# A change to a kernel

A Trainium2 kernel in raw Bass. Each change is traced through the code before it is run; then its result is given, and at the end why.

## The inputs

From the reference program:

~~~python
kernel_name = 'mk_conv_preact_d4_conv_nhwc16_r4_50ad56'
~~~

The reference program's inputs, by name, type and shape:

~~~text
x: float32 [4, 128, 128, 16]
L0_conv_h0: float32 [16, 16, 1, 1]
L0_conv_numerators: float32 [4, 16, 16, 8, 8]
L0_conv_denumerator: float32 [16, 16, 8, 8]
L1_conv_Wq: float32 [8, 8, 16, 4096]
L1_conv_bq: float32 [4096]
L1_conv_Wk: float32 [8, 8, 16, 4096]
L1_conv_bk: float32 [4096]
L1_conv_Wv: float32 [8, 8, 16, 4096]
L1_conv_bv: float32 [4096]
L1_conv_ln_scale: float32 [16]
L1_conv_ln_bias: float32 [16]
L1_conv_Wout: float32 [8, 8, 64, 1024]
L1_conv_bout: float32 [1024]
L2_conv_filters: float32 [3, 3, 16, 16]
L2_conv_bias: float32 [16]
L3_conv_h0: float32 [16, 16, 1, 1]
L3_conv_numerators: float32 [4, 16, 16, 8, 8]
L3_conv_denumerator: float32 [16, 16, 8, 8]
~~~

## The kernel

This version passes the check below. Parts that the changes do not touch are left out, as marked.

~~~python
from contextlib import ExitStack
import numpy as np
import concourse.bass as bass
from concourse import mybir
ALU = mybir.AluOpType
ACT = mybir.ActivationFunctionType
AX = mybir.AxisListType
F32 = mybir.dt.float32
def allocators(nc, ctx, prefix):
    sems = []
    def clear():
        nc.clear_and_free_semaphores(sems)
        nc.all_engine_barrier()
    ctx.callback(clear)
    def sb(name, shape, dt=F32):
        return ctx.enter_context(nc.sbuf_tensor(prefix + name, shape, dt))
    def ps(name, shape):
        return ctx.enter_context(nc.psum_tensor(prefix + name, shape, F32))
    def sem(name):
        sems.append(nc.alloc_semaphore(name=prefix + name))
        return sems[-1]
    return sb, ps, sem
L, FW, B, C = 128, 64, 4, 16
LAGS = 4
HALF = L // 2
# ... lines 26 to 65 left out
    for par in range(2):
# ... lines 67 to 75 left out
def patch_tables():
# ... lines 77 to 88 left out
    for n, m in enumerate((q, k)):
        for d in range(2):
            two[n, 0, 64 * d:64 * d + 64, d] = m
    pix, grp = np.arange(128) % 64, np.arange(128) % 16 // 2
# ... lines 93 to 99 stand in the diff
def split_high(eng, out, src):
    return eng.activation(out, src, ACT.Copy)
def split_low(eng, out, src, high):
    return eng.tensor_tensor(out, src, high.bitcast(F32), ALU.subtract)
# ... lines 104 to 106 left out
    return pe.matmul(out, w[1], x[0], start=False, stop=last)
def store_filters(eng, scratch, stage, stored, pair, jp, piece):
# ... lines 109 to 115 stand in the diff
    LAG_GROUPS = {1: range(0, 3), 2: range(3, 6), 3: range(6, 8)}
    SLOT_UNITS = {4: range(0, 3), 5: range(3, 6), 6: range(6, 9), 7: range(9, 12), 8: range(12, 16)}
    LAST = 3
    KB, PIECES = L // 8, 8
    with ExitStack() as ctx:
        sb, ps, sem = allocators(nc, ctx, "f_")
        taps_ab = sb("taps_ab", [65, UNITS, 2, PAIRS])
        taps_q = sb("taps_q", [65, 17, 128])
        taps_p = sb("taps_p", [128, 2, L])
# ... lines 125 to 131 stand in the diff
                                      for n in range(4))
# ... lines 133 to 139 stand in the diff
        h0s = early[0:65, 896:1408].rearrange("p (y i j) -> p y i j", y=2, i=C)
        h0_taps = early[0:65, 1408:1920].rearrange("p (u n) -> p u n", u=UNITS)
        ab = ps("ab", [128, 16, 2, 2, PAIRS])
        ring = [ps(f"ring{k}", [128, 512]) for k in range(4)]
        raw_in, consts_in, h0_in = sem("raw_in"), sem("consts_in"), sem("h0_in")
        taps_in, chunk_ready, rows_ready = sem("taps_in"), sem("chunk_ready"), sem("rows_ready")
        turned, turned_out, edges_set, taps_ready = sem("turned"), sem("turned_out"), sem("edges_set"), sem("taps_ready")
# ... lines 147 to 151 left out
        tables_in, stats_ready = sem("tables_in"), sem("stats_ready")
        image_in = [sem(f"image_in{b}") for b in range(B)]
        block = ctx.enter_context(nc.Block())
# ... lines 155 to 172 left out
        def _(sp):
            for layer in range(2):
                for ab_ in range(2):
                    src = io[("den", "num")[ab_] + str(layer)].rearrange("(t a) b p q -> t (a b) (p q)", t=2)
                    for t in range(2):
                        sp.dma_start(raw[:, layer * 4 + ab_ * 2 + t, :], src[t]).then_inc(raw_in, 16)
            sp.dma_start(ident, const["ident"]).then_inc(raw_in, 16)
            sp.dma_start(inv_h[:], const["inv_h"]).then_inc(consts_in, 16)
            sp.dma_start(respread_raw[:], const["respread"]).then_inc(consts_in, 16)
            for layer in range(2):
                h0 = io[f"h0{layer}"].rearrange("i j a b -> (a b) (i j)")
                sp.dma_start(h0s[:, layer], h0.broadcast_to([65, 256])).then_inc(h0_in, 16)
            sp.dma_start(taps_q[:], const["taps_q"].rearrange("k (b m) -> k b m", b=17)).then_inc(taps_in, 16)
            sp.dma_start(taps_p[:], const["taps_p"].rearrange("k (o n) -> k o n", o=2)).then_inc(taps_in, 16)
# ... lines 187 to 192 stand in the diff
                store_filters(sp, scratch, stage, stored, pair, jp, piece)
# ... lines 194 to 200 left out
            for piece in range(PIECES):
                store(UNITS // 2 - 1, 0, piece)
# ... lines 203 to 209 stand in the diff
            mm.then_inc(chunk_ready, 1)
        def second_axis(q, octet):
# ... lines 212 to 214 left out
            for part in range(2):
                if octet < SETS - 1:
                    for r in range(4):
                        mm = nc.tensor.matmul(ab[:, 4 * r:4 * r + 4, part], taps_p[32 * r:32 * r + 32, part],
                                              rows[32 * r:32 * r + 32, 4 * octet:4 * octet + 4], start=True, stop=True)
                else:
                    mm = nc.tensor.matmul(ab[:, 0, part], taps_p[0:32, part], rows[0:32, 16], start=True, stop=True)
# ... lines 222 to 400 left out
            def reciprocal(q, blk):
                if blk >= NB:
                    return
                n, f, s = q * NB + blk, width(blk), blk % DEEP
                dve.wait_ge(mag_ready, n + 1)
                nc.vector.reciprocal(rec[:, s, 0:f], mag[:, s, 0:f]).then_inc(rec_ready, 1)
# ... lines 407 to 468 left out
KB, RING, NEAR = L // 2 // LAGS, 4, 11
EVEN, ODD, SUM = range(3)
EARLY = 2
def filter_tensor(nc, name):
    return nc.sbuf_tensor(name, [128, RING, 3, C, 2, 4 * KB], F32)
def image_stats(nc, image, stats, b):
    for g in range(8):
# ... lines 476 to 482 stand in the diff
def sum_filters(eng, filt, k):
    even, odd, both = (filt[0:64, k, phase, :, :, 0:4 * NEAR] for phase in range(3))
    return eng.tensor_tensor(both, even, odd, ALU.add)
def filters_of(filt, k, phases, lower, column, first):
    some = filt[64 * lower:64 * lower + 64, k, phases, :, column, 0:4 * (NEAR if phases.start == SUM else KB)]
    if first:
        return some.rearrange("p h j (n s) -> p (h j) n s", s=4)[:, :, :, 1:4]
    return some.rearrange("p h j n -> p (h j) n")
# ... lines 491 to 497 stand in the diff
    POINTS, HALVES_DONE = 11, 6
    SPREAD = (0, 1, 2, 3, 5, 6, 7, 8)
    LAST_PAIR, FETCH_AT = 7, 5
    LAST_BATCH = RING * (N_BATCHES - 1)
# ... lines 502 to 507 stand in the diff
        if i % 3 == 2:
            ROW_ORDER.append((1, i // 3))
    ROW_ORDER += [(1, i) for i in range(C // 3, C)]
    LAST_EVEN = max(v for v, (par, i) in enumerate(ROW_ORDER) if par == 0)
    FIRST_LOAD_AT = LAST_EVEN + 3
# ... lines 513 to 519 stand in the diff
        dev = sb("dev", [128, 32, 2])
        spread = sb("spread", [128, 32, 2])
        mean = sb("mean", [128, 32])
# ... lines 523 to 528 stand in the diff
        rows = shifted[:, RING - 1]
        cols = spare[:].rearrange("p a r n -> p (a r n)").rearrange("p (i b h) -> p i b h", i=C, b=B)
        total = spare[:, 0].rearrange("p r n -> p (r n)").rearrange("p (k m t) -> p k m t", k=RING, t=HALF)
        out = spare[:, 1].rearrange("p r n -> p (r n)")[:, 0:RING * B * L].rearrange("p (k b t q) -> p k b t q", k=RING, b=B, q=2)
        prod = filt[:].rearrange("p k h j c n -> p (k h j c n)")[:, 0:2 * C * B * L].rearrange("p (o j n) -> p o j n", o=2, j=C)
        acc = [[ps(f"acc{k}{phase}", [128, 2 * B, HALF]) for phase in range(3)] for k in range(2)]
        direct = [ps(f"direct{k}", [128, B, L]) for k in range(2)]
        turn = [a[:].rearrange("p (b g) t -> p b (g t)", b=B) for a in (*acc[0], acc[1][2])]
        freq = [acc[1][k][:].rearrange("p (b g) t -> p b (g t)", b=B) for k in range(2)]
        tot = direct[1][:].rearrange("p b f -> p (b f)")[:, 0:64]
        img = [a[:].rearrange("p (j g) t -> p j (g t)", j=4) for a in (*acc[0], *acc[1])] + [a[:] for a in direct]
        zeroed = sem("zeroed")
        sum_ready, mean_ready, dev_ready, sq_ready = sem("sum_ready"), sem("mean_ready"), sem("dev_ready"), sem("sq_ready")
        spread_ready, var_ready, std_ready, rstd_ready = sem("spread_ready"), sem("var_ready"), sem("std_ready"), sem("rstd_ready")
# ... lines 543 to 547 left out
        filt_summed, rows_summed, turned, edge_set = (sem(n) for n in ("filt_summed", "rows_summed", "turned", "edge_set"))
        progress, odd_out, both_ready, parted, acc_out = (sem(n) for n in ("progress", "odd_out", "both_ready", "parted", "acc_out"))
# ... lines 550 to 556 stand in the diff
            return v > LAST_EVEN and v % 2 == 1
        def store_rows(eng, v, par, i, c):
            eng.dma_start(scratch["spectrum"][c, i, par * FW:(par + 1) * FW],
                          rows[FW * c:FW * (c + 1), v % 4].rearrange("p b q t -> p (b q t)")).then_inc(rows_stored[v % 4], 16)
        def load_rows(eng, g, k, s):
            at = scratch["spectrum"].rearrange("c i s n -> (c i) (s n)")[:, 4 * B * ROW * g + B * ROW * s:4 * B * ROW * g + B * ROW * (s + 1)]
            eng.dma_start(shifted[:, k, s].rearrange("p b q t -> p (b q t)")[:, 0:RUN],
                          bass.AP(tensor=at.tensor, offset=at.offset + 1, ap=[[L * B * ROW, 2 * C], [1, LAGS], [1, RUN]])).then_inc(rows_in[k], 16)
# ... lines 565 to 573 left out
        def _(sp):
# ... lines 575 to 617 left out
            for place, pieces in enumerate((range(0, 12), range(12, 24), range(24, 32))):
                for m in pieces:
                    sp.wait_ge(progress, POINTS * (LAST_BATCH + 1 + place) + max(0, m - pieces[0] - 1))
# ... lines 621 to 623 left out
            for c in range(2):
                at = slice(4 * (LAST_BATCH - GROUPS // 2), FW - 4)
                sp.dma_start(prod[FW * c + at.start:FW * c + at.stop, 1], scratch["products"][FW + at.start:FW + at.stop, :, c]).then_inc(late_in, 16)
            sp.wait_ge(acc_out, GROUPS)
# ... lines 628 to 633 stand in the diff
                if i >= 4:
                    pe.wait_ge(cols_ready, i - 3)
                for b in range(B):
                    mm = nc.tensor.transpose(turn[i % 4][:, b], image[:, b, :, i], ident[:])
                mm.then_inc(turn_ready, 1)
            nc.tensor.matmul(tot.rearrange("p (n s) -> p n s", s=2), average[:],
                             stats[:].rearrange("p n (s k) -> p n s k", k=3)[:, :, :, 1], start=True, stop=True).then_inc(sum_ready, 1)
# ... lines 641 to 676 left out
            def group(n, k):
# ... lines 678 to 691 left out
                if g:
                    pe.wait_ge(turned, 2 * g)
                pe.wait_ge(rows_summed, g + 1)
                product(k, SUM)
# ... lines 696 to 705 stand in the diff
            pe.wait_ge(inv_in, 16)
            pe.wait_ge(even_in, 16 * C)
            pe.wait_ge(acc_out, GROUPS - 1)
            for u in range(3):
                back(u, 0)
            pe.wait_ge(acc_out, GROUPS)
            for u in range(3, AHEAD):
                back(u, 0)
            pe.wait_ge(odd_in, 16 * C)
            pe.wait_ge(late_in, 16 * 2)
            pe.wait_ge(last_in, 16 * 8)
# ... lines 717 to 725 stand in the diff
                pool.wait_ge(filt_in[k], 64 * (n + 1))
                sum_filters(nc.gpsimd, filt, k).then_inc(filt_summed, 1)
            for k in range(EARLY):
                sum_of_filters(0, k)
            pool.wait_ge(freq_ready, 2 * C)
            for n in range(N_BATCHES):
                for k in range(RING):
                    if RING * n + k >= EARLY:
                        sum_of_filters(n, k)
# ... lines 735 to 740 stand in the diff
            dve.memset(rows[:, :, :, :, 0:LAGS].rearrange("p k b q t -> p (k b q) t"), 0.0).then_inc(zeroed, 1)
            nc.vector.memset(odd[:, :, :, 0:1], 0.0).then_inc(edge_set, 1)
            sample = stats[:].rearrange("p n (s k) -> p n s k", k=3)
            dve.wait_ge(sum_ready, 1)
            nc.vector.tensor_reduce(mean[:], tot.rearrange("p (n s) -> p n s", s=2), AX.X, ALU.add).then_inc(mean_ready, 1)
            dve.wait_ge(mean_ready, 1)
            nc.vector.tensor_tensor(dev[:], sample[:, :, :, 1], mean[:].unsqueeze(2).broadcast_to([128, 32, 2]),
                                    ALU.subtract).then_inc(dev_ready, 1)
# ... lines 749 to 780 left out
            def finish(n, k):
                dve.wait_ge(progress, POINTS * (RING * n + k + 1))
                dve.wait_ge(both_ready, RING * n + k + 1)
                nc.vector.tensor_tensor(out[:, k, :, :, 1], acc_of(k, SUM), both[:, k % 2], ALU.subtract).then_inc(parted, 1)
                late = out[:, k].rearrange("p b t q -> p b (t q)")[:, :, FAR_AT:]
                dve.wait_ge(parted, RING * n + k + 1)
                nc.vector.tensor_tensor(late, late, direct[k % 2][:, :, 0:FAR], ALU.add).then_inc(acc_out, 1)
            dve.wait_ge(edge_set, 1)
            for n in range(N_BATCHES):
# ... lines 790 to 799 stand in the diff
                stage, stored = staged
                for at in range(4, 8):
                    store_filters(act, scratch, stage, stored, LAST_PAIR, 1, at)
# ... lines 803 to 805 left out
            nc.scalar.activation(std[:], var[:], ACT.Sqrt, bias=eps[:, 0:1]).then_inc(std_ready, 1)
# ... lines 807 to 837 left out
            def store(n, k):
# ... lines 839 to 842 left out
            for g in range(GROUPS):
# ... lines 844 to 846 left out
                if g < GROUPS - 1:
                    store(*divmod(g, RING))
# ... lines 849 to 854 stand in the diff
                    act.dma_start(out_dram[b], image[:, b]).then_inc(out_stored, 16)
                act.wait_ge(out_stored, 16 * B)
PATCHES = 1024
N = 512
def slabs(w):
    return w.rearrange("r s c (d n) -> d (s c) r n", d=8)
def moments_tensors(sb, ps):
    return (sb("average", [128, 128]), sb("eps", [128, 1]), sb("stats", [128, B, 8, 6]), sb("dev", [128, B, 16]),
# ... lines 863 to 958 stand in the diff
    USED_AT = {v: n for n, v in enumerate(USE_ORDER)}
# ... lines 960 to 966 stand in the diff
        bias = [sb(f"bias_{n}", [128, 8, 4]) for n in "qkv"]
        scale_shift = sb("scale_shift", [128, 8, 2])
        bout = sb("bout", [128, 8])
        eps = sb("eps", [128, 1])
# ... lines 971 to 973 left out
        with nc.sbuf_tensor(tag + "spill", [128, SPILLED, N], F32) as spill:
# ... lines 975 to 978 left out
        bank = [ps(f"bank{k}", [128, N]) for k in range(8)]
# ... lines 980 to 984 left out
        xs = raw[:, 1]
# ... lines 986 to 994 left out
        added_up, mean_done, centred, squared, paired, squares_added, var_done, std_ready, inverted = (sem(n) for n in (
            "added_up", "mean_done", "centred", "squared", "paired", "squares_added", "var_done", "std_ready", "inverted"))
        v_done, spilled, normed_ready, affine_ready, used = (sem(n) for n in ("v_done", "spilled", "normed_ready", "affine_ready", "used"))
        out_in = [sem(f"out_in{k}") for k in range(2)]
        out_high, out_low, tile_done, acc_done, summed, stored, rest_in = (sem(n) for n in (
            "out_high", "out_low", "tile_done", "acc_done", "summed", "stored", "rest_in"))
        xs_in, scaled, x_high, x_low = sem("xs_in"), sem("scaled"), sem("x_high"), sem("x_low")
        block = ctx.enter_context(nc.Block())
        @block.sync
        def _(sp):
# ... lines 1005 to 1040 left out
            for half in range(2):
# ... lines 1042 to 1048 left out
                if half == 0:
                    for g in range(2):
                        sp.wait_ge(low[g], STEPS + 6)
                    load_query_or_key(Q, 1, 0)
                    for g in range(2):
                        sp.wait_ge(low[g], STEPS + 7)
                    sp.dma_start(xs, scratch["patches"][1]).then_inc(xs_in, 16)
                for j in range(2, 32):
                    load_out(half, j)
                    if half == 0 and j == 16:
                        sp.wait_ge(x_low, 2)
                        load_query_or_key(K, 1, 0)
                    if j == 31:
                        sp.wait_ge(out_low, 32 * half + 29)
                        sp.dma_start(rest_of_x, scratch["patches"][half]).then_inc(rest_in, 16)
# ... lines 1064 to 1068 left out
        def _(pe):
# ... lines 1070 to 1503 left out
def local_conv(nc, io, image, tables, scratch, const, tag):
    with ExitStack() as ctx:
        sb, ps, sem = allocators(nc, ctx, tag)
        xt = sb("xt", [128, 8, PATCHES])
# ... lines 1508 to 1514 stand in the diff
        edge = sb("edge", [96, B, 16, L])
        res = sb("res", [128, 3, 4, L])
        acc = [ps(f"acc{k}", [128, 4, L]) for k in range(3)]
        turn = [ps(f"turn{k}", [128, 4, 128]) for k in range(3)]
        zeroed, w_in, ident_in, bias_in = sem("zeroed"), sem("w_in"), sem("ident_in"), sem("bias_in")
        edge_in = [sem(f"edge_in{b}") for b in range(B)]
        acc_done, res_ready, turned, moved = sem("acc_done"), sem("res_ready"), sem("turned"), sem("moved")
        xt_in = [sem(f"xt_in{b}") for b in range(B)]
        average_in, stats_ready, step, sum_ready = sem("average_in"), sem("stats_ready"), sem("step"), sem("sum_ready")
        std_ready, normed, border = sem("std_ready"), sem("normed"), sem("border")
        tables_in, image_ready = sem("tables_in"), sem("image_ready")
        sample = stats[:].rearrange("p b r (s k) -> p b (r s) k", k=3)
        block = ctx.enter_context(nc.Block())
        @block.sync
        def _(sp):
            for b in range(B):
                sp.dma_start(xt[:, :, 256 * b:256 * b + 256], scratch["patches"][b // 2][:, :, 256 * (b % 2):256 * (b % 2) + 256]
                             ).then_inc(xt_in[b], 16)
            sp.dma_start(average[:], const["average_groups"]).then_inc(average_in, 16)
            sp.wait_ge(border, 2)
            for b in range(B):
                sp.wait_ge(normed, b + 1)
                for dy in range(3):
                    for side in range(2):
                        rows = padded[16 * 7:128] if side == 0 else padded[0:16]
                        sp.dma_start(edge[32 * dy + 16 * side:32 * dy + 16 * side + 16, b],
                                     rows[:, b, 2 * side:2 * side + 16, dy:dy + L]).then_inc(edge_in[b], 16)
            sp.dma_start(average_2[:], const["average"]).then_inc(tables_in, 16)
            sp.dma_start(fwd_w[:], const["fwd_w"]).then_inc(tables_in, 16)
            sp.wait_ge(tables_in, 32)
        @block.gpsimd
        def _(pool):
            pool.memset(band[:], 0.0)
            pool.memset(cross[:], 0.0).then_inc(zeroed, 1)
            pool.memset(padded[:, :, 0:18:17, :], 0.0).then_inc(border, 1)
            pool.wait_ge(border, 1)
            pool.memset(padded[:, :, :, 0:L + 2:L + 1], 0.0).then_inc(border, 1)
        @block.scalar
        def _(act):
            act.wait_ge(zeroed, 1)
            for s in range(8):
                for dx in range(3):
                    at = s + dx - 1
                    if 0 <= at < 8:
                        act.dma_start(band[C * at:C * at + C, :, C * s:C * s + C],
                                      io["filters3"][:, dx].rearrange("y i j -> i y j")).then_inc(w_in, 16)
            for dy in range(3):
                act.dma_start(cross[32 * dy:32 * dy + 16, 0:C], io["filters3"][dy, 0]).then_inc(w_in, 16)
                act.dma_start(cross[32 * dy + 16:32 * dy + 32, 7 * C:8 * C], io["filters3"][dy, 2]).then_inc(w_in, 16)
            act.dma_start(ident[:], const["ident"]).then_inc(ident_in, 16)
            for s in range(8):
                act.dma_start(bias[C * s:C * s + C, :], io["bias3"].rearrange("(c o) -> c o", o=1)).then_inc(bias_in, 16)
            act.wait_ge(step, 6)
            nc.scalar.activation(std[:], var[:], ACT.Sqrt, bias=eps[:, 0:1]).then_inc(std_ready, 1)
            for t in range(16):
                b, w4 = t // 4, t % 4
                act.wait_ge(turned, t + 1)
                nc.scalar.activation(image[:, b, 32 * w4:32 * w4 + 32, :].rearrange("h w c -> h (w c)"),
                                     turn[t % 3][:].rearrange("h a n -> h (a n)"), ACT.Copy).then_inc(moved, 1)
        @block.tensor
        def _(pe):
            pe.wait_ge(average_in, 16)
            pe.wait_ge(stats_ready, 8 * B)
            nc.tensor.matmul(tot[:], average[:], sample[:, :, :, 1], start=True, stop=True).then_inc(sum_ready, 1)
            pe.wait_ge(step, 5)
            nc.tensor.matmul(tot[:], average[:], spread[:], start=True, stop=True).then_inc(sum_ready, 1)
            pe.wait_ge(border, 2)
            pe.wait_ge(w_in, 16 * 28)
            pe.wait_ge(ident_in, 16)
            def turn_tile(t):
                pe.wait_ge(res_ready, t + 1)
                if t >= 3:
                    pe.wait_ge(moved, t - 2)
                for k in range(4):
                    mm = nc.tensor.transpose(turn[t % 3][:, k], res[:, t % 3, k], ident[:])
                mm.then_inc(turned, 1)
            for t in range(16):
                b, w4 = t // 4, t % 4
                if t >= 3:
                    pe.wait_ge(res_ready, t - 2)
                pe.wait_ge(normed, b + 1)
                for dy in range(3):
                    nc.tensor.matmul(acc[t % 3][:], band[:, dy], padded[:, b, 4 * w4 + 1:4 * w4 + 5, dy:dy + L],
                                     start=dy == 0, stop=False)
                if w4 == 0:
                    pe.wait_ge(edge_in[b], 16 * 6)
                nc.tensor.matmul(acc[t % 3][:], cross[:], edge[:, b, 4 * w4:4 * w4 + 4], start=False, stop=True).then_inc(acc_done, 1)
                if t >= 1:
                    turn_tile(t - 1)
            turn_tile(15)
        @block.vector
        def _(dve):
# ... lines 1607 to 1645 left out
            dve.wait_ge(image_ready, B)
def build(nc, io, const, out):
    scratch = {
        "filters": nc.dram_tensor("filters_dram", (GROUPS, 128, 8, 2, 256), F32, kind="Internal").ap(),
        "spectrum": nc.dram_tensor("spectrum_dram", (2, C, L, B * ROW), F32, kind="Internal").ap(),
        "products": nc.dram_tensor("products_dram", (L, C, 2, B * L), F32, kind="Internal").ap(),
# ... lines 1652 to 1671 stand in the diff
        tables = tables_tensors(sb)
# ... lines 1673 to 1679 stand in the diff
    "L1_conv_ln_scale": "ln_scale", "L1_conv_ln_bias": "ln_bias", "L1_conv_Wout": "Wout", "L1_conv_bout": "bout",
# ... lines 1681 to 1683 left out
def kernel(**inputs):
# ... lines 1685 to 1689 left out
    arrays, io, const = {}, {}, {}
    for name, short in INPUTS.items():
        a = _np.ascontiguousarray(inputs[name])
        arrays[f"in_{name}"] = a
        io[short] = nc.dram_tensor(f"in_{name}", a.shape, _mybir.dt.from_np(a.dtype), kind="ExternalInput").ap()
    for layer in range(2):
# ... lines 1696 to 1699 left out
        const[name] = nc.dram_tensor(f"const_{name}", a.shape, _mybir.dt.float32, kind="ExternalInput").ap()
    out = nc.dram_tensor("out_dram", (4, 128, 128, 16), _mybir.dt.float32, kind="ExternalOutput").ap()
# ... lines 1702 to 1704 left out
~~~

## The check

Each version is built for the chip and then run in the instruction-level simulator with its race detector on. The run must end, and the outputs must be finite and agree with the reference within bounds. A version can fail by a data race, a semaphore race, a deadlock, NaN or inf, wrong values, a read of memory that it has not written, or a refusal by the build. The simulator fills memory that was never written with NaN and refuses most reads of bytes that still belong to an earlier tile.

## Change 1, to the kernel above

~~~diff
--- before.py
+++ after.py
@@ -93,7 +93,7 @@
     return {
         "patch_q": two[0, 0].reshape(128, 256), "patch_k": two[1, 0].reshape(128, 256), "patch_back": back,
         "over_dims": (pix[:, None] == pix) / 16.0, "average_groups": (grp[:, None] == grp) / 256.0,
-        "average": np.full((128, 128), 1 / 256), "ident": np.eye(128),
+        "average": np.full((128, 128), 1 / 256), "ident": np.eye(128), "groups": grp[:, None] == np.arange(8),
     }
 R32 = mybir.dt.float32r
 GROUPS = L // 4
@@ -109,7 +109,7 @@
     n = GROUPS // 8
     return eng.dma_start(scratch["filters"][n * piece:n * piece + n, :, pair, jp].rearrange("g p n -> p g n"),
                          stage[:, jp, n * piece:n * piece + n].rearrange("p g m k s -> p g (m k s)")).then_inc(stored[jp], 16)
-def build_filters(nc, io, image, spare, tables, stage, stored, scratch, const):
+def build_filters(nc, io, image, spare, tables, stage, lags, stored, scratch, const):
     UNITS, PAIRS = 16, 32
     NB, SETS, CHUNKS, DEEP = 9, 5, 4, 3
     CHUNK_AT = {4: 0, 5: 1, 6: 2, 8: 3}
@@ -125,7 +125,7 @@
         rows = sb("rows", [128, 17, 2, PAIRS])
         inv_h = sb("inv_h", [L, 3, L])
         respread = sb("respread", [L, 2, 2 * 128], R32)
-        ident_0, average, fwd_w, stats = tables
+        ident_0, average, fwd_w, stats, groups = tables
         held = image[:].rearrange("p b w c -> p (b w c)")
         size = DEEP * 8 * PAIRS
         den, sq, straight, crossed = (held[:, 2 * size * n:2 * size * (n + 1)].rearrange("p (s f t n) -> p s f t n", s=DEEP, f=8, t=2)
@@ -133,7 +133,6 @@
         mag, rec = (held[:, size * n:size * (n + 1)].rearrange("p (s f n) -> p s f n", s=DEEP, f=8) for n in range(8, 10))
         nyq = sb("nyq", [128, 2, PAIRS])
         spec = spare[:].rearrange("p a r n -> p (a r n)").rearrange("p (k c n f) -> p k c n f", k=2, c=2, n=PAIRS)
-        lags = sb("lags", [128, 2, 2, L // LAGS, C, LAGS], R32)
         early = stage[:].rearrange("p j g m k s -> p (j g m k s)")
         raw = early[:, 0:512].rearrange("p (t n) -> p t n", t=8)
         ident, respread_raw = early[:, 512:640], early[:, 640:896]
@@ -187,6 +186,7 @@
             sp.dma_start(ident_0[:], const["ident"]).then_inc(tables_in, 16)
             sp.dma_start(average[:], const["average"]).then_inc(tables_in, 16)
             sp.dma_start(fwd_w[:], const["fwd_w"]).then_inc(tables_in, 16)
+            sp.dma_start(groups[:], const["groups"]).then_inc(tables_in, 16)
             def store(pair, jp, piece):
                 if piece == 0:
                     sp.wait_ge(far_out, KB * (2 * pair + jp + 1))
@@ -203,7 +203,7 @@
             sp.wait_ge(spec_ready, UNITS)
             for b in range(B):
                 sp.dma_start(image[:, b], io["x"][b]).then_inc(image_in[b], 16)
-            sp.wait_ge(tables_in, 48)
+            sp.wait_ge(tables_in, 64)
         def first_axis(q, c, bank):
             for m, b in enumerate(blocks_of(c)):
                 mm = nc.tensor.matmul(chunk(bank)[:, m], taps_q[:, b], taps_ab[:, q], start=True, stop=True)
@@ -476,7 +476,7 @@
         op = nc.vector.bn_stats(stats[:, 8 * b + g], image[:, b, :, 2 * g:2 * g + 2])
     return op
 def tables_tensors(sb):
-    return sb("ident", [128, 128]), sb("average", [128, 128]), sb("fwd_w", [L, 2, 128]), sb("stats", [128, 32, 6])
+    return sb("ident", [128, 128]), sb("average", [128, 128]), sb("fwd_w", [L, 2, 128]), sb("stats", [128, 32, 6]), sb("groups", [128, 8])
 def load_filters(eng, filt, scratch, layer, g, k, q):
     return eng.dma_start(filt[0:64, k, EVEN:SUM, 4 * q:4 * q + 4].rearrange("p h j c n -> p h (j c n)"),
                          scratch["filters"][g:g + 1, :, 4 * layer + q].rearrange("o (h p) j n -> p (o h) (j n)", h=2))
@@ -491,7 +491,7 @@
 def lower_columns(eng, filt, k, phases, column, first):
     return eng.activation(filters_of(filt, k, phases, 1, column, first), filters_of(filt, k, phases, 0, 1 - column, first), ACT.Copy,
                           scale=1.0 if column else -1.0)
-def filtered_layer(nc, layer, image, tables, staged, spare, filt, scratch, const, out_dram, tag):
+def filtered_layer(nc, io, layer, image, tables, staged, patches, spare, filt, scratch, const, out_dram, tag):
     N_BATCHES = GROUPS // RING
     RUN = B * ROW - LAGS
     FAR_AT, FAR = 2 * LAGS * NEAR, L - 2 * LAGS * NEAR
@@ -502,6 +502,7 @@
     QUARTERS = 4
     UNITS = [(quarter, b) for b in range(B) for quarter in range(QUARTERS)]
     AHEAD = 8
+    PATCH_TILES = {8: (0, 1), 9: (2, 3), 10: (4, 5), 12: (6, 7), 14: (8, 9), 15: (10, 11)}
     ROW_ORDER = []
     for i in range(C):
         ROW_ORDER.append((0, i))
@@ -513,7 +514,7 @@
     TURN_AT = {19: (slice(EVEN, SUM), 0), 22: (slice(EVEN, SUM), 1), 25: (slice(SUM, 3), 0), 28: (slice(SUM, 3), 1)}
     with ExitStack() as ctx:
         sb, ps, sem = allocators(nc, ctx, tag)
-        ident, average, fwd_w, stats = tables
+        ident, average, fwd_w, stats, groups = tables
         inv_w = sb("inv_w", [128, 2, L])
         eps = sb("eps", [128, 1])
         warm = sb("warm", [128, 1])
@@ -523,6 +524,8 @@
         var = sb("var", [128, 32])
         std = sb("std", [128, 32])
         rstd = sb("rstd", [128, 32])
+        with nc.sbuf_tensor(tag + "xt", [128, 8, PATCHES], F32) as xt:
+            pass
         shifted = sb("shifted", [128, RING, 4, B, 2, HALF + LAGS])
         odd = sb("odd", [128, 2, B, 1 + HALF])
         both = sb("both", [128, 2, B, HALF])
@@ -550,7 +553,25 @@
         prod_stored = [sem(f"prod_stored{k}") for k in range(RING)]
         inv_in, even_in, odd_in, late_in, last_in = sem("inv_in"), sem("even_in"), sem("odd_in"), sem("late_in"), sem("last_in")
         done, added, out_stored = sem("done"), sem("added"), sem("out_stored")
+        image_ready, sums_done, means_done, centred, squared, paired, vars_done, roots_done, selected = (sem(n) for n in (
+            "image_ready", "sums_done", "means_done", "centred", "squared", "paired", "vars_done", "roots_done", "selected"))
+        inverted, moments_ready = sem("inverted"), sem("moments_ready")
+        slab_in = [sem(f"slab_in{k}") for k in range(2)]
+        w_high, w_low, tiles, moved, scaled, x_high, x_low = (sem(n) for n in (
+            "w_high", "w_low", "tiles", "moved", "scaled", "x_high", "x_low"))
+        if patches is not None:
+            x, w, norm_mean, norm_rstd, patches_stored = patches
+            bank = [*acc[0], *acc[1], *direct]
+            turn_bank = [bank[(0, 1)[t % 2] if t < 14 else t - 8] for t in range(16)]
+            turn_tile = [a[:].rearrange("p a t -> p (a t)").rearrange("p (k n) -> p k n", k=4) for a in turn_bank]
+            norm_tot = acc[0][2][:].rearrange("p a t -> p (a t)")[:, 0:32]
+            sample_of = [stats[:, 16 * half:16 * half + 16].rearrange("p n (s k) -> p n s k", k=3) for half in range(2)]
+            chosen = sb("chosen", [128, 2, 8])
         block = ctx.enter_context(nc.Block())
+        def place(u):
+            if patches is None or u < 8:
+                return u % 8
+            return 3 + (u - 8) % 5
         def acc_of(k, phase):
             return acc[k % 2][phase][:, 0:B]
         def shared(v):
@@ -628,6 +649,16 @@
             for freq_at in range(2):
                 for c in range(2):
                     move_products(sp, GROUPS - 1, freq_at, c)
+            if patches is not None:
+                sp.dma_start(spare[:, 0], slabs(io["Wq"])[0]).then_inc(slab_in[0], 16)
+                sp.wait_ge(last_in, 16 * 8)
+                sp.dma_start(spare[:, 1], slabs(io["Wk"])[0]).then_inc(slab_in[1], 16)
+                for b in range(B):
+                    sp.wait_ge(moved, 4 * b + 4)
+                    sp.dma_start(scratch["patches"][b // 2][:, :, 256 * (b % 2):256 * (b % 2) + 256],
+                                 xt[:, :, 256 * b:256 * b + 256]).then_inc(patches_stored[b], 16)
+                for b in range(2, 4):
+                    sp.wait_ge(patches_stored[b], 16)
         @block.tensor
         def _(pe):
             def turn_channel(i):
@@ -696,10 +727,26 @@
             for n in range(N_BATCHES):
                 for k in range(RING):
                     group(n, k)
+            def turn_patches(t):
+                if t % 4 == 0:
+                    pe.wait_ge(added, t + 4)
+                if 2 <= t < 14:
+                    pe.wait_ge(moved, t - 1)
+                for k in range(4):
+                    b, ww = (4 * t + k) // 16, (4 * t + k) % 16
+                    mm = nc.tensor.transpose(turn_tile[t][:, k], image[:, b, 8 * ww:8 * ww + 8, :].rearrange("h s c -> h (s c)"), ident[:])
+                mm.then_inc(tiles, 1)
+            def total_means(half):
+                pe.wait_ge(image_ready, 8 * half + 8)
+                nc.tensor.matmul(norm_tot.rearrange("p (n s) -> p n s", s=2), average[:], sample_of[half][:, :, :, 1],
+                                 start=True, stop=True).then_inc(sums_done, 1)
+            def total_spreads(half):
+                pe.wait_ge(paired, half + 1)
+                nc.tensor.matmul(norm_tot, average[:], spread[:, 0:16].rearrange("p n s -> p (n s)"), start=True, stop=True).then_inc(sums_done, 1)
             def back(u, par):
                 quarter, b = UNITS[u]
                 for j in range(4):
-                    mm = nc.tensor.matmul(img[u % 8][:, j], prod[:, par, 4 * quarter + j, L * b:L * b + L], inv_w[:, par],
+                    mm = nc.tensor.matmul(img[place(u)][:, j], prod[:, par, 4 * quarter + j, L * b:L * b + L], inv_w[:, par],
                                           start=par == 0 and j == 0, stop=par == 1 and j == 3)
                 if par == 1:
                     mm.then_inc(done, 1)
@@ -717,9 +764,21 @@
             for u in range(AHEAD):
                 back(u, 1)
             for u in range(AHEAD, len(UNITS)):
-                pe.wait_ge(added, u - AHEAD + 1)
+                pe.wait_ge(added, u - AHEAD + 1 if patches is None else u - 4)
                 back(u, 0)
                 back(u, 1)
+                if patches is not None:
+                    for t in PATCH_TILES.get(u, ()):
+                        turn_patches(t)
+                    if u == 11:
+                        total_means(0)
+                    if u == 13:
+                        total_spreads(0)
+            if patches is not None:
+                for t in range(12, 16):
+                    turn_patches(t)
+                total_means(1)
+                total_spreads(1)
         @block.gpsimd
         def _(pool):
             def sum_of_filters(n, k):
@@ -735,6 +794,10 @@
                     pool.wait_ge(rows_in[k], 64 * (n + 1))
                     at = shifted[:, k].rearrange("p s b q t -> p (s b) q t")
                     nc.gpsimd.tensor_tensor(total[:, k], at[:, :, 0, 0:HALF], at[:, :, 1, 0:HALF], ALU.add).then_inc(rows_summed, 1)
+            if patches is not None:
+                for k in range(2):
+                    pool.wait_ge(w_high, k + 1)
+                    split_low(nc.gpsimd, w[k][:, 1], heads_of(spare[:, k], 0), w[k][:, 0]).then_inc(w_low, 1)
         @block.vector
         def _(dve):
             dve.memset(eps[:], 1e-5)
@@ -790,10 +853,56 @@
                 for k in range(RING):
                     drain(n, k)
                     finish(n, k)
+            def centre_groups(half):
+                dve.wait_ge(sums_done, 2 * half + 1)
+                nc.vector.tensor_reduce(mean[:, 0:16], norm_tot.rearrange("p (n s) -> p n s", s=2), AX.X, ALU.add).then_inc(means_done, 1)
+                dve.wait_ge(means_done, half + 1)
+                nc.vector.tensor_tensor(dev[:, 0:16], sample_of[half][:, :, :, 1], mean[:, 0:16].unsqueeze(2).broadcast_to([128, 16, 2]),
+                                        ALU.subtract).then_inc(centred, 1)
+                dve.wait_ge(centred, half + 1)
+                nc.vector.tensor_tensor(dev[:, 0:16], dev[:, 0:16], dev[:, 0:16], ALU.mult).then_inc(squared, 1)
+                dve.wait_ge(squared, half + 1)
+                nc.vector.scalar_tensor_tensor(out=spread[:, 0:16], in0=sample_of[half][:, :, :, 2], scalar=1.0 / 128, in1=dev[:, 0:16],
+                                               op0=ALU.mult, op1=ALU.add).then_inc(paired, 1)
+                pick_groups(norm_mean[:, 2 * half:2 * half + 2], mean[:, 0:16], 2 * half)
+            def pick_groups(out, values, n):
+                nc.vector.tensor_tensor(chosen[:], values.rearrange("p (b g) -> p b g", b=2),
+                                        groups[:].unsqueeze(1).broadcast_to([128, 2, 8]), ALU.mult).then_inc(selected, 1)
+                dve.wait_ge(selected, n + 1)
+                return nc.vector.tensor_reduce(out, chosen[:], AX.X, ALU.add)
+            def select_groups(half):
+                dve.wait_ge(sums_done, 2 * half + 2)
+                nc.vector.tensor_reduce(var[:, 0:16], norm_tot.rearrange("p (n s) -> p n s", s=2), AX.X, ALU.add).then_inc(vars_done, 1)
+                dve.wait_ge(roots_done, half + 1)
+                nc.vector.reciprocal(rstd[:, 0:16], std[:, 0:16]).then_inc(inverted, 1)
+                dve.wait_ge(inverted, half + 1)
+                pick_groups(norm_rstd[:, 2 * half:2 * half + 2], rstd[:, 0:16], 2 * half + 1).then_inc(moments_ready, 1)
+                dve.wait_ge(moments_ready, half + 1)
             for u, (quarter, b) in enumerate(UNITS):
                 dve.wait_ge(done, u + 1)
                 at = image[:, b, :, 4 * quarter:4 * quarter + 4]
-                nc.vector.tensor_tensor(at, at, img[u % 8].rearrange("p j w -> p w j"), ALU.add).then_inc(added, 1)
+                nc.vector.tensor_tensor(at, at, img[place(u)].rearrange("p j w -> p w j"), ALU.add).then_inc(added, 1)
+                if patches is not None:
+                    dve.wait_ge(added, u + 1)
+                    for g in range(2 * quarter, 2 * quarter + 2):
+                        op = nc.vector.bn_stats(stats[:, 8 * b + g], image[:, b, :, 2 * g:2 * g + 2])
+                    op.then_inc(image_ready, 1)
+                    if u == 11:
+                        centre_groups(0)
+                    if u == 13:
+                        select_groups(0)
+            if patches is not None:
+                centre_groups(1)
+                for b in range(2):
+                    at = slice(256 * b, 256 * b + 256)
+                    dve.wait_ge(patches_stored[b], 16)
+                    nc.vector.tensor_scalar(xt[:, :, at], xt[:, :, at], norm_mean[:, b:b + 1], norm_rstd[:, b:b + 1],
+                                            ALU.subtract, ALU.mult).then_inc(scaled, 1)
+                select_groups(1)
+                for b in range(2):
+                    at = slice(256 * b, 256 * b + 256)
+                    dve.wait_ge(x_high, b + 1)
+                    split_low(nc.vector, x[:, 1, :, at], xt[:, :, at], x[:, 0, :, at]).then_inc(x_low, 1)
         @block.scalar
         def _(act):
             if staged is not None:
@@ -849,6 +958,31 @@
             act.wait_ge(acc_out, GROUPS)
             for m in range(4, 8):
                 move_products(act, GROUPS - 1, m // 2, m % 2)
+            def move_tile(t):
+                act.wait_ge(tiles, t + 1)
+                nc.scalar.activation(xt[:, :, 64 * t:64 * t + 64], turn_tile[t].rearrange("p k (h r) -> p r (k h)", r=8),
+                                     ACT.Copy).then_inc(moved, 1)
+            def split_slab(k):
+                act.wait_ge(slab_in[k], 16)
+                split_high(nc.scalar, w[k][:, 0], heads_of(spare[:, k], 0)).then_inc(w_high, 1)
+            def take_root(half):
+                act.wait_ge(vars_done, half + 1)
+                nc.scalar.activation(std[:, 0:16], var[:, 0:16], ACT.Sqrt, bias=eps[:, 0:1]).then_inc(roots_done, 1)
+            if patches is not None:
+                split_slab(0)
+                for t in range(6):
+                    move_tile(t)
+                split_slab(1)
+                for t in range(6, 8):
+                    move_tile(t)
+                take_root(0)
+                for t in range(8, 16):
+                    move_tile(t)
+                for b in range(2):
+                    at = slice(256 * b, 256 * b + 256)
+                    act.wait_ge(scaled, b + 1)
+                    split_high(nc.scalar, x[:, 0, :, at], xt[:, :, at]).then_inc(x_high, 1)
+                take_root(1)
             if out_dram is not None:
                 for b in range(B):
                     act.wait_ge(added, QUARTERS * (b + 1))
@@ -863,96 +997,7 @@
             sb("spread", [128, B, 16]), sb("var", [128, B]), sb("std", [128, B]), ps("tot", [128, B, 16]))
 def heads_of(slab, g):
     return slab.rearrange("p r (e h) -> p r h e", h=4)[:, :, 2 * g:2 * g + 2, :]
-def to_patches(nc, io, image, mean, rstd, raw, x, w, scratch, const, tag):
-    with ExitStack() as ctx:
-        sb, ps, sem = allocators(nc, ctx, tag)
-        ident = sb("ident", [128, 128])
-        xt = sb("xt", [128, 8, PATCHES])
-        average, eps, stats, dev, spread, var, std, tot = moments_tensors(sb, ps)
-        turn = [ps(f"turn{k}", [128, 4, L]) for k in range(4)]
-        ident_in, average_in, turned, moved, stored = (sem(n) for n in ("ident_in", "average_in", "turned", "moved", "stored"))
-        xs = sb("xs", [128, 8, N])
-        next_in = [sem(f"next_in{k}") for k in range(2)]
-        w_high, w_low, scaled, x_high, x_low = (sem(n) for n in ("w_high", "w_low", "scaled", "x_high", "x_low"))
-        stats_ready, step, sum_ready, std_ready = sem("stats_ready"), sem("step"), sem("sum_ready"), sem("std_ready")
-        sample = stats[:].rearrange("p b r (s k) -> p b (r s) k", k=3)
-        block = ctx.enter_context(nc.Block())
-        @block.sync
-        def _(sp):
-            sp.dma_start(ident[:], const["ident"]).then_inc(ident_in, 16)
-            sp.dma_start(average[:], const["average_groups"]).then_inc(average_in, 16)
-            for k, name in enumerate(("Wq", "Wk")):
-                sp.dma_start(raw[:, k], slabs(io[name])[0]).then_inc(next_in[k], 16)
-            for half in range(2):
-                sp.wait_ge(moved, 8 * half + 8)
-                sp.dma_start(scratch["patches"][half], xt[:, :, N * half:N * half + N]).then_inc(stored, 16)
-            sp.wait_ge(stored, 32)
-        @block.tensor
-        def _(pe):
-            pe.wait_ge(ident_in, 16)
-            for t in range(16):
-                if t >= 4:
-                    pe.wait_ge(moved, t - 3)
-                for k in range(4):
-                    b, ww = (4 * t + k) // 16, (4 * t + k) % 16
-                    mm = nc.tensor.transpose(turn[t % 4][:, k], image[:, b, 8 * ww:8 * ww + 8, :].rearrange("h s c -> h (s c)"),
-                                             ident[:])
-                mm.then_inc(turned, 1)
-            pe.wait_ge(average_in, 16)
-            pe.wait_ge(stats_ready, 8 * B)
-            nc.tensor.matmul(tot[:], average[:], sample[:, :, :, 1], start=True, stop=True).then_inc(sum_ready, 1)
-            pe.wait_ge(step, 5)
-            nc.tensor.matmul(tot[:], average[:], spread[:], start=True, stop=True).then_inc(sum_ready, 1)
-        @block.scalar
-        def _(act):
-            for t in range(16):
-                act.wait_ge(turned, t + 1)
-                nc.scalar.activation(xt[:, :, 64 * t:64 * t + 64], turn[t % 4][:].rearrange("p k (h r) -> p r (k h)", r=8),
-                                     ACT.Copy).then_inc(moved, 1)
-            for k in range(2):
-                act.wait_ge(next_in[k], 16)
-                split_high(nc.scalar, w[k][:, 0], heads_of(raw[:, k], 0)).then_inc(w_high, 1)
-            act.wait_ge(step, 6)
-            nc.scalar.activation(std[:], var[:], ACT.Sqrt, bias=eps[:, 0:1]).then_inc(std_ready, 1)
-            for b in range(2):
-                act.wait_ge(scaled, b + 1)
-                split_high(nc.scalar, x[:, 0, :, 256 * b:256 * b + 256], xs[:, :, 256 * b:256 * b + 256]).then_inc(x_high, 1)
-        @block.gpsimd
-        def _(pool):
-            for k in range(2):
-                pool.wait_ge(w_high, k + 1)
-                split_low(nc.gpsimd, w[k][:, 1], heads_of(raw[:, k], 0), w[k][:, 0]).then_inc(w_low, 1)
-        @block.vector
-        def _(dve):
-            dve.memset(eps[:], 1e-5).then_inc(step, 1)
-            for b in range(B):
-                dve.wait_ge(moved, 4 * b + 4)
-                for r in range(8):
-                    nc.vector.bn_stats(stats[:, b, r], xt[:, r, 256 * b:256 * b + 256]).then_inc(stats_ready, 1)
-            dve.wait_ge(sum_ready, 1)
-            nc.vector.tensor_reduce(mean[:], tot[:], AX.X, ALU.add).then_inc(step, 1)
-            dve.wait_ge(step, 2)
-            nc.vector.tensor_tensor(dev[:], sample[:, :, :, 1], mean[:].unsqueeze(2).broadcast_to([128, B, 16]),
-                                    ALU.subtract).then_inc(step, 1)
-            dve.wait_ge(step, 3)
-            nc.vector.tensor_tensor(dev[:], dev[:], dev[:], ALU.mult).then_inc(step, 1)
-            dve.wait_ge(step, 4)
-            nc.vector.scalar_tensor_tensor(out=spread[:], in0=sample[:, :, :, 2], scalar=1.0 / 128, in1=dev[:],
-                                           op0=ALU.mult, op1=ALU.add).then_inc(step, 1)
-            dve.wait_ge(sum_ready, 2)
-            nc.vector.tensor_reduce(var[:], tot[:], AX.X, ALU.add).then_inc(step, 1)
-            dve.wait_ge(std_ready, 1)
-            nc.vector.reciprocal(rstd[:], std[:]).then_inc(step, 1)
-            dve.wait_ge(step, 7)
-            for b in range(2):
-                at = slice(256 * b, 256 * b + 256)
-                nc.vector.tensor_scalar(xs[:, :, at], xt[:, :, at], mean[:, b:b + 1], rstd[:, b:b + 1],
-                                        ALU.subtract, ALU.mult).then_inc(scaled, 1)
-            for b in range(2):
-                at = slice(256 * b, 256 * b + 256)
-                dve.wait_ge(x_high, b + 1)
-                split_low(nc.vector, x[:, 1, :, at], xs[:, :, at], x[:, 0, :, at]).then_inc(x_low, 1)
-def patch_mixer(nc, io, x, w, mean, rstd, raw, scratch, const, tag):
+def patch_mixer(nc, io, x, w, store, mean, rstd, raw, scratch, const, tag):
     STEPS, SPLITS, SLABS, SPILLED, RING = 16, 24, 12, 8, 3
     BANK_OF_ROW, LAST_ROWS = (3, 4, 5, 6, 7, 2, 0, 1), (6, 7, 5, 0, 1, 2, 3, 4)
     USE_ORDER = [8, 9, 10, 11] + [v for n in range(8) for v in (n, 12 + n)] + list(range(20, 32))
@@ -960,7 +1005,6 @@
     Q, K = 0, 1
     with ExitStack() as ctx:
         sb, ps, sem = allocators(nc, ctx, tag)
-        store = sb("store", [128, 4, 8, N])
         with nc.sbuf_tensor(tag + "sums", [128, 4, N], F32) as sums:
             pass
         u_out = sb("u_out", [128, 2, 2, N], R32)
@@ -1508,7 +1552,7 @@
         padded = sb("padded", [128, B, 18, L + 2])
         average, eps, stats, dev, spread, var, std, tot = moments_tensors(sb, ps)
         mean, rstd = sb("mean", [128, B]), sb("rstd", [128, B])
-        ident, average_2, fwd_w, stats_2 = tables
+        ident, average_2, fwd_w, stats_2, groups = tables
         band = sb("band", [128, 3, 128])
         cross = sb("cross", [96, 128])
         bias = sb("bias", [128, 1])
@@ -1652,20 +1696,28 @@
         "patches": nc.dram_tensor("patches_dram", (2, 128, 8, N), F32, kind="Internal").ap(),
     }
     with nc.sbuf_tensor("mean1", [128, B], F32) as mean, nc.sbuf_tensor("rstd1", [128, B], F32) as rstd:
-        with nc.sbuf_tensor("raw_weights", [128, 2, 8, 512], F32) as raw:
-            with ExitStack() as ctx:
-                sb, ps, sem = allocators(nc, ctx, "a_")
-                image = sb("image0", [128, B, L, C])
+        with ExitStack() as ctx:
+            sb, ps, sem = allocators(nc, ctx, "p_")
+            patches_stored = [sem(f"patches_stored{b}") for b in range(B)]
+            raw = sb("raw_weights", [128, 2, 8, 512])
+            with nc.sbuf_tensor("image0", [128, B, L, C], F32) as image:
+                pass
+            x = sb("xn", [128, 2, 8, N], R32)
+            with nc.sbuf_tensor("stage", [128, 2, GROUPS, 4, L // 8, 4], F32) as stage:
+                pass
+            with filter_tensor(nc, "filt0") as filt:
+                pass
+            store = sb("store", [128, 4, 8, N])
+            with nc.sbuf_tensor("lags", [128, 2, 2, L // LAGS, C, LAGS], R32) as lags:
+                pass
+            w = [sb(f"w{k}", [128, 2, 8, 2, 128], R32) for k in range(2)]
+            with ExitStack() as inner:
+                sb, ps, sem = allocators(nc, inner, "a_")
                 tables = tables_tensors(sb)
                 stored = [sem(f"stored{k}") for k in range(2)]
-                with nc.sbuf_tensor("stage", [128, 2, GROUPS, 4, L // 8, 4], F32) as stage:
-                    build_filters(nc, io, image, raw, tables, stage, stored, scratch, const)
-                with filter_tensor(nc, "filt0") as filt:
-                    filtered_layer(nc, 0, image, tables, (stage, stored), raw, filt, scratch, const, None, "c0_")
-            with nc.sbuf_tensor("xn", [128, 2, 8, N], R32) as x:
-                with nc.sbuf_tensor("w0", [128, 2, 8, 2, 128], R32) as w0, nc.sbuf_tensor("w1", [128, 2, 8, 2, 128], R32) as w1:
-                    to_patches(nc, io, image, mean, rstd, raw, x, (w0, w1), scratch, const, "tp_")
-                    patch_mixer(nc, io, x, (w0, w1), mean, rstd, raw, scratch, const, "m_")
+                build_filters(nc, io, image, raw, tables, stage, lags, stored, scratch, const)
+                filtered_layer(nc, io, 0, image, tables, (stage, stored), (x, w, mean, rstd, patches_stored), raw, filt, scratch, const, None, "c0_")
+            patch_mixer(nc, io, x, w, store, mean, rstd, raw, scratch, const, "m_")
     with ExitStack() as ctx:
         sb, ps, sem = allocators(nc, ctx, "e_")
         image = sb("image1", [128, B, L, C])
@@ -1673,7 +1725,7 @@
         local_conv(nc, io, image, tables, scratch, const, "l_")
         with filter_tensor(nc, "filt1") as filt:
             with nc.sbuf_tensor("spare", [128, 2, 8, 512], F32) as spare:
-                filtered_layer(nc, 1, image, tables, None, spare, filt, scratch, const, out, "c3_")
+                filtered_layer(nc, io, 1, image, tables, None, None, spare, filt, scratch, const, out, "c3_")
 INPUTS = {
     "x": "x", "L0_conv_h0": "h00", "L0_conv_numerators": "num0", "L0_conv_denumerator": "den0",
     "L1_conv_Wq": "Wq", "L1_conv_bq": "bq", "L1_conv_Wk": "Wk", "L1_conv_bk": "bk", "L1_conv_Wv": "Wv", "L1_conv_bv": "bv",
~~~

### Trace

1. The diff in order.
- `groups` constant [128,8]. `build_filters` takes `lags` as an argument and adds a fourth `tables_in` DMA, so the wait goes 48→64.
- `tables_tensors` returns five tensors.
- `filtered_layer` gains `io`, `patches`, `PATCH_TILES`, aliased `xt`, about 20 semaphores, `place(u)`, `turn_bank`, `norm_tot` and `chosen`.
- SP adds slab loads into `spare` and four patch stores. PE adds transposes and moment matmuls. Pool adds low splits. DVE adds `bn_stats`, moments, scaling and low splits. Act adds tile moves, high splits and roots.
- `to_patches` is deleted, `patch_mixer` receives `store`, and the top level relays SBUF.

2. Layout. `image0` is 4·128·16·4 = 32768 bytes, and so is `xn`, so `x` lies exactly over `image`. From the next base: `stage` 64 KiB, `filt0` 4·3·16·2·64·4 = 96 KiB, `store` 64 KiB. `lags` is 32 KiB at offset 64 KiB, and `w[0]`, `w[1]` are 16 KiB each on the same place. `prod` takes 2·16·4·128·4 = 64 KiB of `filt`, ending exactly where `w[0]` starts. `lags` is live beside `stage` only, and `filt` comes after that block.

3. Space. Raw 32768, x 32768, store 65536 and w 32768 give 163840. Mean and rstd add 32, tables 2848. In the layer: `inv_w` 1024, small ones up to 1088, `shifted` 34816, `odd` 2080, `both` 2048, `chosen` 64. The sum is 207840 against about 208 KiB. The old layer held image, raw and filt, the same 160 KiB, so growth is `groups` 32 plus `chosen` 64 bytes. It fits.

4. Is `xt` (32768 bytes, starting where `shifted` starts) overwritten while `shifted` is live? Act has passed `act.wait_ge(acc_out, GROUPS)`, and `finish` waits `progress` for all 32 groups. PE waited `rows_summed` for each, covering Pool's reads. `odd` starts at 34816, beyond `xt`. No overlap in time.

5. Slab loads. `spare[:, 0]` holds `total`; SP waited `acc_out` GROUPS, after PE's last sum product. `spare[:, 1]` holds `out`; SP waits `last_in` 128 for all eight last moves. Groups 28 to 30 were stored from `out` and come back through `late_in`; the waits before those loads are in left-out lines, but the loads need the stores complete. `w[0]` over the filter tail comes after `acc_out` 32 on Act, and Pool's write follows `w_high`.

6. Unit banks. u=0..7 take banks 0..7. u=8..15 take 3,4,5,6,7,3,4,5, with wait `added` u-4. u=8: bank 3 needs unit 3 drained, `added` 4: equal. u=12: bank 7 needs 8: equal. u=13: bank 3 again, unit 8, needs 9: equal. u=15: bank 5, unit 10, needs 11: equal.

7. Tile banks. t=0,1 in banks 0,1 at u=8 with `added` ≥4. t=2 waits `moved` 1, which is tile 0. t=13 waits `moved` 12, tile 11. t=14 and 15 use banks 6 and 7, last held by units 11 and 12; t=12 waited `added` 16. `norm_tot` is bank 2: its first write follows `image_ready` 8. Spreads wait `paired`, after DVE's reduce. Means for half 1 wait `image_ready` 16, issued by DVE after `select_groups(0)`. No concurrent access to one bank remains.

8. Does the interleaving hang?
- u=11: PE finishes `back`, then means needs 8 image readies; DVE has them after unit 7. DVE at u=11 needs `done` 12, then `sums_done` 1: both given.
- u=12: tile 7 needs `moved` 6; Act's `split_slab(1)` follows move 5 and needs only `last_in` work.
- u=13: spreads wait `paired` 1, from DVE at u=11. DVE's `select_groups(0)` needs `sums_done` 2, then `roots_done` 1; Act reaches that root after tile 7, already made at u=12.
- u=14: tile 8 needs `added` 12 and `moved` 7; tile 9 needs `moved` 8, before the root. u=15: tile 10 needs `moved` 9, after the root, which needs no later PE work.
- End: tiles 12..15, means 1, `centre_groups(1)`, spreads 1. DVE scales both before `select_groups(1)`; Act splits both, then takes root 1, then DVE goes on. No cycle.

9. DVE neighbours. `norm_mean[:, 0:2]` comes from a reduce without an increment and is later a pointer scalar. The Trainium skill's Vector engine page says a same-engine read-after-write needs a wait or an intervening op. `dve.wait_ge(moments_ready, 1)` waits on a later op in the strict FIFO, covering it. `chosen` is read after `selected` n+1, with n = 0,1,2,3 in call order. `mean`, `dev`, `rstd` have `means_done`, `centred`/`squared`, `inverted`. `bn_stats` follows `added` u+1, and its outputs return through PE's `image_ready` and `sums_done`.

10. In-place scaling of `xt` against DRAM stores: batches 0 and 1 wait `patches_stored[b]`; batches 2 and 3 are never scaled. `x` over `image`: Act's first write follows `tiles` 16 (all transposes) and `scaled` 1. That increment stands after `centre_groups(1)`, behind every `bn_stats`. DVE's low split waits `x_high`. SP closes stores 2 and 3 before `patch_mixer`.

11. Values. Unit u=4b+quarter covers groups 2·quarter and the next, channels 4·quarter to +3: matches. Each statistic has two records of 128 samples; 128 rows × 2 records × 1/256 is the group mean, and M2/128 + dev² is right for spread. `groups` picks g = p%16//2, matching the (s c) order of the patches. `(k h)` merges since 16·8 = 128.

12. Names. `for place, pieces` is local to SP's function and does not disturb PE or DVE. `groups` is unfilled in layer 1 but never read there, as `patches` is None. The waits of `to_patches` go with the deleted function. Whether another `tables_in` wait exists is in left-out lines; the printed one is raised to 64 = 4·16. The cast of the bool constant is also unseen; its table is declared float32 like the float64 ones.

13. The riskiest access is `x` written over `image`, closed by `act.wait_ge(tiles, t + 1)` at t=15 with `act.wait_ge(scaled, b + 1)`. No printed line leads to a fault, so the forecast is that the check is met.

Verdict before the run: it passes the check (chance of passing: 82 in 100).

### Result

The version passed the check. It also gave the right result on a Trainium2 chip.

## Why change 1 passed

A near version failed with a data race:

~~~text
RaceCondition: Single-core race (core 0)
WRITE(m_eps) without proper synchronization with prior op READ(c0_xt) that updates p_patches_stored3 to 16, but this WRITE only waited on p_patches_stored3 >= 0. The prior op is SDMA packets on HWDGE queue of SP (qSPDynamicHW) engines 0,1,2,3,4,5,6,7,8,9,10,11,12,13,14,15 (#497 on engine 0).
Prior Instruction I-10517 :  SP DMACopy wait:S[c0_moved]>=16 out=[dt.float32@patches_dram_set+524544:[[512, 1024], [1, 1], [1, 256]]] in=[dt.float32@c0_xt_set+768:[[8192, 128], [1024, 8], [1, 256]]] queue=qSPDynamicHW mode=Copy oob_is_err=True cce_op=AluOpType.bypass single_packet=False ant_dge_precooked=False  update:S[p_patches_stored3]+=16
[cut]
~~~

From that version to this one (the hunks that bear on the fault; 4 others are left out):

~~~diff
--- before.py
+++ after.py
@@ -658,4 +658,6 @@
                     sp.dma_start(scratch["patches"][b // 2][:, :, 256 * (b % 2):256 * (b % 2) + 256],
                                  xt[:, :, 256 * b:256 * b + 256]).then_inc(patches_stored[b], 16)
+                for b in range(2, 4):
+                    sp.wait_ge(patches_stored[b], 16)
         @block.tensor
         def _(pe):
@@ -1098,6 +1097,4 @@
                     for g in range(2):
                         sp.wait_ge(low[g], STEPS + 7)
-                    for b in range(2, 4):
-                        sp.wait_ge(patches_stored[b], 16)
                     sp.dma_start(xs, scratch["patches"][1]).then_inc(xs_in, 16)
                 for j in range(2, 32):
~~~

The change lays `xt` over space that `patch_mixer` reuses, and SP still reads it late: the last store waits `moved` 16 and reads `xt[:, :, 256 * b:256 * b + 256]`. DVE waits `patches_stored[b]` only for batches 0 and 1. For batches 2 and 3, `for b in range(2, 4): sp.wait_ge(patches_stored[b], 16)` at the end of SP's block holds the layer open until the reads have landed.

The near version lacked that line. It waited for the same semaphores inside `patch_mixer`, on SP, before loading `scratch["patches"][1]`. That orders the DRAM read, but not the mixer's first SBUF writes. Its message names this: `WRITE(m_eps)` against `READ(c0_xt)` at `c0_xt_set+768`, which is 256·3, with only `p_patches_stored3 >= 0` waited.

The rule comes from the message, and the DMA page of the Trainium skill agrees: only the full increment of 16 shows that a DMA has finished.

`x` over `image` is safe because Act moves tile 15, waiting `tiles` 16, and waits `scaled` before its first write.

The trace in hindsight. The forecast was right. Step 10 decided it: it noted that batches 2 and 3 are never scaled, so DVE does not wait for their stores, and that SP closes both before `patch_mixer`. Step 13 ranked `x` over `image` as riskiest, while the near version broke at the `xt` stores. The bank waits of step 6, the tile waits of steps 7 and 8 and the 207840 bytes of step 3 recount as written. Step 5 rested partly on left-out lines for the stores of groups 28 to 30, and step 12 on unseen `tables_in` waits and the cast of the bool table; the pass settles these for the checker, and the chip gave the right result.

To carry over. When a change puts a DMA's SBUF source in space that the next phase reallocates, check that each store's full completion count is waited before that phase first writes those bytes; a later wait on one queue that guards only the DRAM copy does not protect the SBUF source.
